# A change to a kernel

A Trainium2 kernel in Tile for eight cores. Each change is traced through the code before it is run; then its result is given, and at the end why.

## The inputs

From the reference program:

~~~python
kernel_name = 'mk_seq_postln_d1_jaxref_r8_4600a5'
~~~

The reference program's inputs, by name, type and shape, before any split over the cores:

~~~text
L0_attn_x: bfloat16 [4, 1024, 256]
L0_attn_wq: bfloat16 [256, 2048]
L0_attn_wk: bfloat16 [256, 512]
L0_attn_wv: bfloat16 [256, 64]
L0_attn_wo: bfloat16 [256, 256]
L0_ffn_in_gamma: bfloat16 [256]
L0_ffn_in_beta: bfloat16 [256]
L0_ffn_agg_w: bfloat16 [256, 256]
L0_ffn_agg_b: bfloat16 [256]
L0_ffn_pn_gamma: bfloat16 [256]
L0_ffn_pn_beta: bfloat16 [256]
L0_ffn_d1_w: bfloat16 [256, 1024]
L0_ffn_d1_b: bfloat16 [1024]
L0_ffn_d2_w: bfloat16 [1024, 256]
L0_ffn_d2_b: bfloat16 [256]
L0_ffn_bc_w: bfloat16 [256, 256]
L0_ffn_bc_b: bfloat16 [256]
L0_ffn_gate_w: bfloat16 [256, 256]
L0_ffn_gate_b: bfloat16 [256]
L0_ffn_out_gamma: bfloat16 [256]
L0_ffn_out_beta: bfloat16 [256]
~~~

## The kernel

This version passes the check below. Lines that stand in the diff are not repeated here, as marked.

~~~python
import ml_dtypes
import numpy as np
import concourse.bass as bass
import concourse.tile as tile
from concourse import mybir
BF = mybir.dt.bfloat16
F32 = mybir.dt.float32
ALU = mybir.AluOpType
ACTF = mybir.ActivationFunctionType
AX = mybir.AxisListType
NEG = -1.0e30
SCALE = 1.0 / np.sqrt(np.float32(128.0))
def input_shard_spec():
    return {"L0_attn_x": (("core_a", "core_b"), None, None)}
def _bf(a):
    return np.ascontiguousarray(np.asarray(a, dtype=np.float32).astype(ml_dtypes.bfloat16))
def _tables():
    inv = (1.0 / 10000.0 ** (np.arange(0, 128, 2).astype(np.float32) / 128)).astype(np.float32)
    pos = np.arange(-64, 1024).astype(np.float32)
    ang = np.outer(inv, pos)
    c = np.repeat(np.cos(ang), 2, axis=0)
    s = np.repeat(np.sin(ang), 2, axis=0)
    s[0::2] *= -1.0
    return c, s
def _mask(rel0, h):
    key = np.arange(128)
    q = np.arange(32)
    q0 = h * 512 + rel0
    j = np.where(key < 96, q0 - 64 + key, key - 96)
    i = q0 + q
    band = (j[:, None] <= i[None, :]) & (j[:, None] > i[None, :] - 64) & (j[:, None] >= 0)
    front = j[:, None] <= i[None, :] - 64
    return np.where(np.where((key < 96)[:, None], band, front), 0.0, NEG)
def kernel(tc, ins, outs):
    nc = tc.nc
    g_ = lambda n: ins["L0_" + n]
# ... lines 37 to 43 stand in the diff
    consts[np.arange(128) ^ 1, 128 + np.arange(128)] = 1.0
    consts[:, 256:288] = _mask(256, 1)
    consts[:, 288:384] = c[:, cols]
    consts[:, 384:480] = s[:, cols]
    hh = np.arange(16)
    consts[:64, 480:496] = (np.arange(64)[:, None] // 16) == (hh[None, :] // 4)
    const_dram = nc.inline_tensor(_bf(consts), name="consts")
    qlast_dram = nc.inline_tensor((np.stack([c[:, -1], s[:, -1]], axis=1) * SCALE).astype(np.float32), name="qlast")
    m0 = np.stack([np.concatenate([_mask(32 * t, h) for t in range(4)], axis=1) for h in range(2)], axis=1)
    mask0_dram = nc.inline_tensor(_bf(m0), name="mask0")
    import contextlib
    with contextlib.ExitStack() as st:
        sb = st.enter_context(tc.sbuf_pool(name="sb", bufs=1))
# ... lines 57 to 144 stand in the diff
            for g in range(4):
                for k in range(2):
                    T.matmul(kc[:, g * 96:(g + 1) * 96], w[:, k, g * 128:(g + 1) * 128], xT[:, k, 576:672], start=k == 0, stop=k == 1)
# ... lines 148 to 154 stand in the diff
        V.tensor_tensor(krc[:], ka[:], kb[:], op=ALU.add)
        qc = psc.tile([128, 64], F32, name="ch")
        for h in range(16):
            for k in range(2):
                T.matmul(qc[:, h:h + 1], wq[:, k, h * 128:(h + 1) * 128], xT[:, k, 671:672], start=k == 0, stop=k == 1)
        ql = sb.tile([128, 16], BF, name="ql")
        V.tensor_copy(ql[:], qc[:, 0:16])
        qa = sb.tile([128, 16], F32, name="qa")
        V.tensor_scalar(qa[:], qc[:, 0:16], qlast[:, 0:1], None, op0=ALU.mult)
        qs_ = psc.tile([128, 64], F32, name="ch")
        T.matmul(qs_[:, 0:16], pswap, ql[:], start=True, stop=True)
        V.scalar_tensor_tensor(
            q80[:].rearrange("p (g r) -> p g r", r=20)[:, :, 0:4],
            qs_[:, 0:16].rearrange("p (g r) -> p g r", r=4), qlast[:, 1:2],
            qa[:].rearrange("p (g r) -> p g r", r=4), op0=ALU.mult, op1=ALU.add)
        vl = psc.tile([96, 64], F32, name="ch")
        for k in range(2):
            T.matmul(vl[:], xT[:, k, 576:672], wv[:, k, :], start=k == 0, stop=k == 1)
        vls = sb.tile([96, 64], BF, name="vls")
        S.copy(vls[:], vl[:])
# ... lines 175 to 185 stand in the diff
        plt = psc.tile([96, 16], BF, name="ch")
        T.transpose(plt[:], plb[:], ident[0:16, 0:16])
        pls = sb.tile([96, 16], BF, name="pls")
        V.tensor_copy(pls[:], plt[:])
        av = psc.tile([64, 16], F32, name="ch")
        T.matmul(av[:], vls[:], pls[:], start=True, stop=True)
        avm = sb.tile([64, 16], F32, name="avm")
        V.tensor_tensor(avm[:], av[:], bmask, op=ALU.mult)
# ... lines 194 to 213 stand in the diff
                    T.matmul(cb[:, m:m + 1], wg[:, k, m * 128:(m + 1) * 128], one1[:], start=k == 0, stop=k == 1)
# ... lines 215 to 372 stand in the diff
            mv = small.tile([128, 2], F32, name="bmv")
            V.bn_aggr(mv[:], bs[:])
            ve = small.tile([128, 1], F32, name="lve")
            V.tensor_scalar(ve[:], mv[:, 1:2], float(eps), None, op0=ALU.add)
# ... lines 377 to 404 stand in the diff
                T.matmul(gt[:], xts[:, k, :], gw[:, k, :], start=False, stop=k == 1)
            th_ = wk2.tile([128, 256], BF, name="th_")
            S.activation(th_[:], gt[:], ACTF.Tanh, scale=0.5)
            oo = wk2.tile([128, 256], BF, name="oo")
# ... lines 409 to 423 stand in the diff
                cc.remote_dma_broadcast_einops(every[:, i, :, :], mine[:, i, :], remote_sem=cc.sems[i], repeat="R p f -> S p R f")
            for i in range(4):
                cc.wait_inc(cc.sems[i], 16, acquire=[every[:, i, :, :]])
        for i in range(4):
            SY.dma_start(out=out_r[i], in_=every[:, i, :, :])
~~~

## The check

Each version is built for the chip and then run in the instruction-level simulator with its race detector on. The run must end, and the outputs must be finite and agree with the reference within bounds. A version can fail by a data race, a semaphore race, a deadlock, NaN or inf, wrong values, a read of memory that it has not written, or a refusal by the build. The simulator fills memory that was never written with NaN and refuses most reads of bytes that still belong to an earlier tile. Tile gives a tile its slot at its first write; tiles of one tag take their slots in the order in which the code first writes them, while other ready work may be reordered; a deadlock over slots is found when the kernel is built. The race detector takes semaphore waits and drains, with what follows from them, as order. Queue order serves between TensorE's matmuls and transposes, except in the row-tile case below; on another engine it does not order a compute instruction's write after an earlier compute instruction's read, whatever the distance. It also counts as data races, when nothing orders them, two engines on one PSUM bank and 32-partition quadrant, reads included; two matmuls from different row tiles of one tiling mode into one bank and quadrant; and two Pool instructions in which different Q7 cores both read or both write the same 16 partitions, the cores being counted from each operand's start partition. A wait on an engine's compute instruction covers its earlier compute instructions. Most reads of SBUF or PSUM bytes last written under another tensor's name are refused, padding included.

## Change 1, to the kernel above

~~~diff
--- before.py
+++ after.py
@@ -37,7 +37,7 @@
     x = g_("attn_x")
     out = outs[0].rearrange("b s d -> (b s) d")
     c, s = _tables()
-    cs_dram = nc.inline_tensor(_bf(np.stack([c, s], axis=1)), name="rope_cs")
+    cs_dram = nc.inline_tensor(_bf(np.stack([c, s, -s], axis=1)), name="rope_cs")
     cols = [*range(64, 96), *range(64 + 960, 64 + 1024)]
     consts = np.zeros((128, 496), np.float32)
     consts[:, 0:128] = np.eye(128)
@@ -57,88 +57,202 @@
         wk2 = st.enter_context(tc.sbuf_pool(name="wk2", bufs=2))
         wk3 = st.enter_context(tc.sbuf_pool(name="wk3", bufs=3))
         small = st.enter_context(tc.sbuf_pool(name="small", bufs=4))
-        psb = st.enter_context(tc.psum_pool(name="psb", bufs=4))
+        psb = st.enter_context(tc.psum_pool(name="psb", bufs=3))
         psm = st.enter_context(tc.psum_pool(name="psm", bufs=2))
-        psc = st.enter_context(tc.psum_pool(name="psc", bufs=2))
+        psc = st.enter_context(tc.psum_pool(name="psc", bufs=3))
         V, S, P, T, SY = nc.vector, nc.scalar, nc.gpsimd, nc.tensor, nc.sync
+        ET = mybir.EngineType
+        st.enter_context(tc.manual_schedule(engines={ET.PE, ET.Activation, ET.DVE, ET.Pool, ET.SP}))
         cst = sb.tile([128, 496], BF, name="cst")
-        S.dma_start(out=cst[:, 0:128], in_=const_dram[:, 0:128])
         ident, pswap, gmask = cst[:, 0:128], cst[:, 128:256], cst[:, 256:288]
         cl, sl, bmask = cst[:, 288:384], cst[:, 384:480], cst[0:64, 480:496]
         xl = sb.tile([64, 256], BF, name="xl")
         xha = sb.tile([64, 256], BF, name="xha")
         xf = sb.tile([32, 256], BF, name="xf")
-        SY.dma_start(out=xl[:], in_=x[0, 960:1024, :])
         wk = sb.tile([128, 2, 512], BF, name="wk")
-        S.dma_start(out=wk[:], in_=g_("attn_wk").rearrange("(k p) n -> p k n", p=128))
-        SY.dma_start(out=xf[:], in_=x[0, 0:32, :])
-        S.dma_start(out=cst[:, 128:496], in_=const_dram[:, 128:496])
         wq = sb.tile([128, 2, 2048], BF, name="wq")
         wq_r = g_("attn_wq").rearrange("(k p) n -> p k n", p=128)
+        xo = sb.tile([128, 4, 256], BF, name="xo")
+        wv = sb.tile([128, 2, 64], BF, name="wv")
+        qlast = sb.tile([128, 2], F32, name="qlast")
+        wo = sb.tile([64, 4, 256], BF, name="wo")
+        vrows = sb.tile([20, 128], BF, name="vrows")
+        aggw = sb.tile([128, 2, 256], BF, name="aggw")
+        cs = sb.tile([128, 3, 576], BF, name="cs")
+        d1w = sb.tile([128, 2, 1024], BF, name="d1w")
+        d2w = sb.tile([128, 8, 256], BF, name="d2w")
+        mask0 = sb.tile([128, 128], BF, name="mask0")
+        bcw = sb.tile([128, 2, 256], BF, name="bcw")
+        gw = sb.tile([128, 2, 256], BF, name="gw")
+        brow = sb.tile([1, 2, 256], BF, name="brow")
+        gb = sb.tile([128, 2, 256], BF, name="gb")
+        kpn = lambda n: g_(n).rearrange("(k p) n -> p k n", p=128)
+        SY.dma_start(out=xl[:], in_=x[0, 960:1024, :])
+        S.dma_start(out=cst[:, 0:128], in_=const_dram[:, 0:128])
+        SY.dma_start(out=wk[:], in_=kpn("attn_wk"))
+        S.dma_start(out=xf[:], in_=x[0, 0:32, :])
         SY.dma_start(out=wq[:, :, 0:1024], in_=wq_r[:, :, 0:1024])
+        S.dma_start(out=cst[:, 128:496], in_=const_dram[:, 128:496])
         S.dma_start(out=wq[:, :, 1024:2048], in_=wq_r[:, :, 1024:2048])
-        pid = SY.partition_id()
-        half = pid % 2
-        xo = sb.tile([128, 4, 256], BF, name="xo")
-        SY.dma_start(out=xo[:], in_=x[0, bass.ds(half * 512, 512), :].rearrange("(i p) d -> p i d", p=128))
-        SY.dma_start(out=xha[:], in_=x[0, 448:512, :])
-        wv = sb.tile([128, 2, 64], BF, name="wv")
-        S.dma_start(out=wv[:], in_=g_("attn_wv").rearrange("(k p) n -> p k n", p=128))
-        qlast = sb.tile([128, 2], F32, name="qlast")
         P.dma_start(out=qlast[:], in_=qlast_dram[:, :])
-        wo = sb.tile([64, 4, 256], BF, name="wo")
-        for g in range(4):
-            P.dma_start(out=wo[g * 16:(g + 1) * 16, :, :], in_=g_("attn_wo")[g * 64:(g + 1) * 64, :].rearrange("(h d) n -> d h n", d=16))
-        vrows = sb.tile([20, 128], BF, name="vrows")
         r0 = 0
         for nm, n in (("agg_b", 2), ("in_gamma", 2), ("in_beta", 2), ("pn_gamma", 2), ("pn_beta", 2), ("d2_b", 2), ("d1_b", 8)):
             P.dma_start(out=vrows[r0:r0 + n, :], in_=g_("ffn_" + nm)[:].rearrange("(r p) -> r p", p=128))
             r0 += n
-        aggw = sb.tile([128, 2, 256], BF, name="aggw")
-        SY.dma_start(out=aggw[:], in_=g_("ffn_agg_w").rearrange("(k p) n -> p k n", p=128))
-        cs = sb.tile([128, 2, 576], BF, name="cs")
+        pid = SY.partition_id()
+        half = pid % 2
+        SY.dma_start(out=xo[:], in_=x[0, bass.ds(half * 512, 512), :].rearrange("(i p) d -> p i d", p=128))
+        S.dma_start(out=wv[:], in_=kpn("attn_wv"))
+        for g in range(4):
+            (SY, S)[g % 2].dma_start(out=wo[g * 16:(g + 1) * 16, :, :], in_=g_("attn_wo")[g * 64:(g + 1) * 64, :].rearrange("(h d) n -> d h n", d=16))
+        SY.dma_start(out=xha[:], in_=x[0, 448:512, :])
+        SY.dma_start(out=aggw[:], in_=kpn("ffn_agg_w"))
+        SY.dma_start(out=d1w[:], in_=kpn("ffn_d1_w"))
         SY.dma_start(out=cs[:], in_=cs_dram[:, :, bass.ds(half * 512, 576)])
-        d1w = sb.tile([128, 2, 1024], BF, name="d1w")
-        SY.dma_start(out=d1w[:], in_=g_("ffn_d1_w").rearrange("(k p) n -> p k n", p=128))
-        d2w = sb.tile([128, 8, 256], BF, name="d2w")
-        SY.dma_start(out=d2w[:], in_=g_("ffn_d2_w").rearrange("(k p) n -> p k n", p=128))
-        mask0 = sb.tile([128, 128], BF, name="mask0")
+        SY.dma_start(out=d2w[:], in_=kpn("ffn_d2_w"))
         SY.dma_start(out=mask0[:], in_=mask0_dram[:, bass.ds(half, 1), :].rearrange("p o n -> p (o n)"))
-        bcw = sb.tile([128, 2, 256], BF, name="bcw")
-        SY.dma_start(out=bcw[:], in_=g_("ffn_bc_w").rearrange("(k p) n -> p k n", p=128))
-        gw = sb.tile([128, 2, 256], BF, name="gw")
-        SY.dma_start(out=gw[:], in_=g_("ffn_gate_w").rearrange("(k p) n -> p k n", p=128))
-        brow = sb.tile([1, 2, 256], BF, name="brow")
         SY.dma_start(out=brow[:, 0, :], in_=g_("ffn_bc_b")[:].unsqueeze(0))
+        SY.dma_start(out=bcw[:], in_=kpn("ffn_bc_w"))
         SY.dma_start(out=brow[:, 1, :], in_=g_("ffn_gate_b")[:].unsqueeze(0))
-        gb = sb.tile([128, 2, 256], BF, name="gb")
+        SY.dma_start(out=gw[:], in_=kpn("ffn_gate_w"))
         SY.dma_start(out=gb[:, 0, :], in_=g_("ffn_out_gamma")[:].unsqueeze(0).to_broadcast([128, 256]))
         SY.dma_start(out=gb[:, 1, :], in_=g_("ffn_out_beta")[:].unsqueeze(0).to_broadcast([128, 256]))
+        mhalf = sb.tile([128, 1], F32, name="mhalf")
+        V.memset(mhalf[:], -0.5)
         onesb = sb.tile([128, 128], BF, name="onesb")
         V.memset(onesb[:], 1.0 / 256.0)
+        monesb = sb.tile([128, 128], BF, name="monesb")
+        V.memset(monesb[:], -1.0 / 256.0)
         onesr = sb.tile([1, 128], BF, name="onesr")
         V.memset(onesr[:], 1.0)
         one1 = sb.tile([128, 1], BF, name="one1")
         V.memset(one1[:], 1.0)
-        mhalf = sb.tile([128, 1], F32, name="mhalf")
-        V.memset(mhalf[:], -0.5)
         q80 = sb.tile([128, 80], BF, name="q80")
         V.memset(q80[:], 0.0)
         vw = sb.tile([128, 16, 4, 17], BF, name="vw")
         V.memset(vw[:, :, :, 16:17], 1.0)
+        warm = sb.tile([1, 4], F32, name="warm")
+        V.memset(warm[:], 0.0)
+        S.activation(warm[:, 1:2], warm[:, 0:1], ACTF.Exp)
         wksw = sb.tile([128, 2, 512], BF, name="wksw")
         wk_p = wk[:].rearrange("p k (n two) -> p k n two", two=2)
         wksw_p = wksw[:].rearrange("p k (n two) -> p k n two", two=2)
-        V.tensor_copy(wksw_p[:, :, :, 0], wk_p[:, :, :, 1])
-        V.tensor_copy(wksw_p[:, :, :, 1], wk_p[:, :, :, 0])
         xT = sb.tile([128, 2, 672], BF, name="xT")
         def rpow(out_, ve_):
             P.tensor_tensor(out_, ve_, mhalf[:], op=ALU.pow)
+        pe_items, act_items, dve_items, pool_items = [], [], [], []
+        def pe(n):
+            for _ in range(n):
+                if pe_items:
+                    act_items.append(pe_items.pop(0)())
+        def ac(n=99):
+            for _ in range(n):
+                if act_items:
+                    f = act_items.pop(0)
+                    if f is not None:
+                        f()
+        def dv(n):
+            for _ in range(n):
+                if dve_items:
+                    dve_items.pop(0)()
+        def po(n):
+            for _ in range(n):
+                if pool_items:
+                    pool_items.pop(0)()
+        def x_item(i):
+            n = 128 if i < 4 else 64
+            src = xo[:, i, :] if i < 4 else xha[:]
+            c0 = 64 + i * 128 if i < 4 else 0
+            def f():
+                tp = psm.tile([128, 2, n], BF, name="mid")
+                for k in range(2):
+                    T.transpose(tp[:, k, :], src[:, k * 128:(k + 1) * 128], ident[0:n, 0:n])
+                return lambda: S.copy(xT[:, :, c0:c0 + n], tp[:])
+            return f
+        kn = [sb.tile([128, 576], BF, name=f"kn{g}") for g in range(4)]
+        ksw = [sb.tile([128, 576], BF, name=f"ksw{g}") for g in range(4)]
+        def k_item(g, v, j):
+            def f():
+                kp = psb.tile([128, 512], F32, name="big")
+                w = (wk, wksw)[v]
+                for k in range(2):
+                    T.matmul(kp[:, 0:288], w[:, k, g * 128:(g + 1) * 128], xT[:, k, j * 288:(j + 1) * 288], start=k == 0, stop=k == 1)
+                return lambda: S.copy((kn, ksw)[v][g][:, j * 288:(j + 1) * 288], kp[:, 0:288])
+            return f
+        vf = sb.tile([128, 4, 16], BF, name="vf")
+        def vf_item():
+            fv = psm.tile([128, 64], F32, name="mid")
+            for k in range(2):
+                T.matmul(fv[96:128, :], xT[:, k, 576:608], wv[:, k, :], start=k == 0, stop=k == 1)
+            return lambda: S.copy(vf[96:128, :, :], fv[96:128, :].rearrange("p (g d) -> p g d", g=4))
+        def v_item(j):
+            def f():
+                vp = psb.tile([128, 512], F32, name="big")
+                for t in range(8):
+                    t0 = (j * 8 + t) * 32
+                    for k in range(2):
+                        T.matmul(vp[0:96, t * 64:(t + 1) * 64], xT[:, k, t0:t0 + 96], wv[:, k, :], start=k == 0, stop=k == 1)
+                return lambda: S.copy(vw[0:96, j * 8:(j + 1) * 8, :, 0:16], vp[0:96, :].rearrange("p (t g d) -> p t g d", t=8, g=4))
+            return f
+        qsb = [sb.tile([128, 4, 512], BF, name=f"qsb{g}") for g in range(4)]
+        def q_item(h):
+            def f():
+                qp = psb.tile([128, 512], F32, name="big")
+                for k in range(2):
+                    T.matmul(qp[:], wq[:, k, h * 128:(h + 1) * 128], xT[:, k, 64:576], start=k == 0, stop=k == 1)
+                return lambda: S.copy(qsb[h // 4][:, h % 4, :], qp[:])
+            return f
+        pe_items += [x_item(i) for i in (4, 0, 1, 2, 3)]
+        for g in range(4):
+            pe_items += [k_item(g, v, j) for v in range(2) for j in range(2)]
+        pe_items += [vf_item, v_item(0), v_item(1)]
+        pe_items += [q_item(h) for h in range(16)]
+        kexp = [[sb.tile([128, 16, 128], BF, name=f"kexp{g}_{v}") for v in range(2)] for g in range(4)]
+        krc = sb.tile([128, 4, 96], BF, name="krc")
+        def k_rope(g, E):
+            ke, kes = kexp[g]
+            def spread(b):
+                return lambda: V.tensor_copy(ke[:, :, b * 32:(b + 1) * 32], kn[g][:, b * 32:b * 32 + 512].rearrange("p (t q) -> p t q", q=32))
+            def last():
+                V.tensor_copy(ke[:, :, 96:128], krc[:, g, 0:32].unsqueeze(1).to_broadcast([128, 16, 32]))
+                SY.dma_start(out=kes[0::2], in_=ke[1::2])
+                SY.dma_start(out=kes[1::2], in_=ke[0::2])
+            return [
+                lambda: E.tensor_tensor(kn[g][:], kn[g][:], cs[:, 0, :], op=ALU.mult),
+                lambda: E.tensor_tensor(ksw[g][:], ksw[g][:], cs[:, 1, :], op=ALU.mult),
+                lambda: E.tensor_tensor(kn[g][:], kn[g][:], ksw[g][:], op=ALU.add),
+            ], [spread(0), spread(1), spread(2), last]
+        qcs = [[sb.tile([128, 2, 4, 128], BF, name=f"qcs{i}_{g}") for g in range(4)] for i in range(4)]
+        def q_rope(i, g, v, E):
+            t0 = 64 + i * 128
+            return lambda: E.tensor_tensor(
+                qcs[i][g][:, v, :, :], qsb[g][:, :, i * 128:(i + 1) * 128],
+                cs[:, 2 * v, t0:t0 + 128].unsqueeze(1).to_broadcast([128, 4, 128]), op=ALU.mult)
+        for g in range(4):
+            E = P if g == 3 else V
+            a, b = k_rope(g, E)
+            if g == 3:
+                pool_items += a
+                kr3 = b
+            else:
+                dve_items += a + b
+        dve_items += kr3
+        dve_items += [lambda: V.tensor_copy(
+            vw[96:128, :, :, 0:16], vf[96:128, :, :].unsqueeze(1).to_broadcast([32, 16, 4, 16]))]
+        for g in range(4):
+            dve_items += [q_rope(0, g, 0, V)]
+            if g % 2:
+                pool_items += [q_rope(0, g, 1, P)]
+            else:
+                dve_items += [q_rope(0, g, 1, V)]
         tp = psm.tile([128, 2, 96], BF, name="mid")
         for k in range(2):
+            T.transpose(tp[:, k, 32:96], xl[:, k * 128:(k + 1) * 128], ident[0:64, 0:64])
+        for k in range(2):
             T.transpose(tp[:, k, 0:32], xf[:, k * 128:(k + 1) * 128], ident[0:32, 0:32])
-            T.transpose(tp[:, k, 32:96], xl[:, k * 128:(k + 1) * 128], ident[0:64, 0:64])
         V.tensor_copy(xT[:, :, 576:672], tp[:])
+        V.tensor_copy(wksw_p[:, :, :, 0], wk_p[:, :, :, 1])
+        V.tensor_copy(wksw_p[:, :, :, 1], wk_p[:, :, :, 0])
         kcs = []
         for v, w in enumerate((wk, wksw)):
             kc = psb.tile([128, 512], F32, name="big")
@@ -148,7 +262,6 @@
             kcs.append(kc)
         ka = sb.tile([128, 4, 96], BF, name="ka")
         kb = sb.tile([128, 4, 96], BF, name="kb")
-        krc = sb.tile([128, 4, 96], BF, name="krc")
         b4 = lambda a: a.unsqueeze(1).to_broadcast([128, 4, 96])
         V.tensor_tensor(ka[:], kcs[0][:, 0:384].rearrange("p (g n) -> p g n", g=4), b4(cl), op=ALU.mult)
         V.tensor_tensor(kb[:], kcs[1][:, 0:384].rearrange("p (g n) -> p g n", g=4), b4(sl), op=ALU.mult)
@@ -175,11 +288,13 @@
         sc = psc.tile([16, 96], F32, name="ch")
         for g in range(4):
             T.matmul(sc[:], q80[:, g * 16:(g + 1) * 16], krc[:, g, :], start=g == 0, stop=g == 3)
+        pe(2)
         mx = sb.tile([16, 1], F32, name="mx")
         V.tensor_reduce(mx[:], sc[:], axis=AX.X, op=ALU.max, negate=True)
         pl = sb.tile([16, 96], F32, name="pl")
         dl = sb.tile([16, 1], F32, name="dl")
         S.activation(pl[:], sc[:], ACTF.Exp, bias=mx[:], accum_out=dl[:])
+        S.activation(warm[:, 2:3], warm[:, 0:1], ACTF.Gelu)
         V.reciprocal(dl[:], dl[:])
         plb = sb.tile([16, 96], BF, name="plb")
         V.tensor_scalar(plb[:], pl[:], dl[:], None, op0=ALU.mult)
@@ -194,20 +309,25 @@
         avr = sb.tile([64, 4], BF, name="avr")
         with nc.allow_low_precision("one nonzero term per sum"):
             V.tensor_reduce(avr[:], avm[:].rearrange("p (g h) -> p h g", g=4), axis=AX.X, op=ALU.add)
+        ac()
+        pe(3)
+        ac()
+        vt = psm.tile([128, 20], BF, name="mid")
+        T.transpose(vt[:], vrows[:], ident[0:20, 0:20])
         yl = psc.tile([128, 2], F32, name="ch")
         for n in range(2):
             for h in range(4):
                 T.matmul(yl[:, n:n + 1], wo[:, h, n * 128:(n + 1) * 128], avr[:, h:h + 1], start=h == 0, stop=h == 3)
-        vt = psm.tile([128, 20], BF, name="mid")
-        T.transpose(vt[:], vrows[:], ident[0:20, 0:20])
         vcol = sb.tile([128, 20], F32, name="vcol")
         V.tensor_copy(vcol[:], vt[:])
         vcb = sb.tile([128, 20], BF, name="vcb")
         V.tensor_copy(vcb[:], vt[:])
-        def fold(w, gam, bet, bias, n, nm):
+        def fold_w(w, gam, n, nm):
             wg = sb.tile([128, 2, n * 128], BF, name="wg" + nm)
             for k in range(2):
                 V.tensor_scalar(wg[:, k, :], w[:, k, :], vcol[:, gam + k:gam + k + 1], None, op0=ALU.mult)
+            return wg
+        def fold_mm(w, wg, bet, n):
             cb = psm.tile([128, 16], F32, name="mid")
             for m in range(n):
                 for k in range(2):
@@ -215,158 +335,114 @@
             for m in range(n):
                 for k in range(2):
                     T.matmul(cb[:, 8 + m:9 + m], w[:, k, m * 128:(m + 1) * 128], vcb[:, bet + k:bet + k + 1], start=k == 0, stop=k == 1)
+            return cb
+        def fold_b(cb, bias, n, nm):
             ncs = sb.tile([128, n], F32, name="ncs" + nm)
             V.tensor_scalar(ncs[:], cb[:, 0:n], -1.0, None, op0=ALU.mult)
             bp = sb.tile([128, n], F32, name="bp" + nm)
             V.tensor_tensor(bp[:], cb[:, 8:8 + n], vcol[:, bias:bias + n], op=ALU.add)
-            return wg, ncs, bp
-        fold_a = fold(aggw, 2, 4, 0, 2, "a")
-        fold_d = fold(d1w, 6, 8, 12, 8, "d")
-        def norm_matmul(src, base, folded, n, e_mul, e_add, out_):
-            wg, ncs, bp = folded
-            z4 = small.tile([128, 2, 2], BF, name="z4")
-            V.tensor_tensor(z4[:, 0, :], src, base, op=ALU.add)
+            return ncs, bp
+        def norm_matmul(z4, wg, n, e_mul, e_add, out_, fold, mid=None, late=None):
+            V.tensor_tensor(z4[:, 1, :], z4[:, 0, :], z4[:, 0, :], op=ALU.mult)
             hp = psc.tile([128, n], F32, name="ch")
-            for m in range(n):
+            def mm(m):
                 for k in range(2):
                     T.matmul(hp[:, m:m + 1], wg[:, k, m * 128:(m + 1) * 128], z4[:, 0, k:k + 1], start=k == 0, stop=k == 1)
-            V.tensor_tensor(z4[:, 1, :], z4[:, 0, :], z4[:, 0, :], op=ALU.mult)
-            sp = psc.tile([128, 2], F32, name="ch")
-            for k in range(2):
-                T.matmul(sp[:], onesb[:], z4[:, :, k], start=k == 0, stop=k == 1)
-            m2 = small.tile([128, 2], F32, name="m2")
-            V.tensor_scalar(m2[:, 0:1], sp[:, 0:1], sp[:, 0:1], None, op0=ALU.mult)
+            for m in range(n // 2):
+                mm(m)
+            sp = psc.tile([128, 4], F32, name="ch")
+            for k in range(2):
+                T.matmul(sp[:, 0:1], onesb[:], z4[:, 0, k:k + 1], start=k == 0, stop=k == 1)
+            for k in range(2):
+                T.matmul(sp[:, 2:4], monesb[:], z4[:, :, k], start=k == 0, stop=k == 1)
+            for m in range(n // 2, n):
+                mm(m)
             ve = small.tile([128, 1], F32, name="ve")
-            V.tensor_scalar(ve[:], sp[:, 1:2], m2[:, 0:1], float(e_add), op0=ALU.subtract, op1=ALU.add)
-            if e_mul != 1.0:
-                V.tensor_scalar(ve[:], sp[:, 1:2], m2[:, 0:1], float(e_mul), op0=ALU.subtract, op1=ALU.mult)
-                V.tensor_scalar(ve[:], ve[:], float(e_add), None, op0=ALU.add)
+            V.tensor_scalar(ve[:], sp[:, 0:1], sp[:, 2:3], sp[:, 3:4], op0=ALU.mult, op1=ALU.subtract)
+            V.tensor_scalar(ve[:], ve[:], float(e_mul), float(e_add), op0=ALU.mult, op1=ALU.add)
             rr = small.tile([128, 1], F32, name="rr")
             rpow(rr[:], ve[:])
-            V.tensor_copy(m2[:, 1:2], sp[:, 0:1])
+            if mid is not None:
+                mid()
+            ncs, bp = fold()
             hm = small.tile([128, n], F32, name="hm%d" % n)
-            V.scalar_tensor_tensor(hm[:], ncs[:], m2[:, 1:2], hp[:], op0=ALU.mult, op1=ALU.add)
+            V.scalar_tensor_tensor(hm[:], ncs[:], sp[:, 0:1], hp[:], op0=ALU.mult, op1=ALU.add)
+            if late is not None:
+                late()
             V.scalar_tensor_tensor(out_, hm[:], rr[:], bp[:], op0=ALU.mult, op1=ALU.add)
+        wga = fold_w(aggw, 2, 2, "a")
+        cba = fold_mm(aggw, wga, 4, 2)
+        z4 = small.tile([128, 2, 2], BF, name="z4")
+        V.tensor_tensor(z4[:, 0, :], yl[:], xT[:, :, 671], op=ALU.add)
         th = small.tile([128, 2], F32, name="th")
-        norm_matmul(yl[:], xT[:, :, 671], fold_a, 2, 1.0 + 1e-6, 1e-11, th[:])
-        zero2 = sb.tile([128, 2], F32, name="zero2")
-        V.memset(zero2[:], 0.0)
-        base, psrc = th, zero2
+        wgd = []
+        def mid_a():
+            pe(4)
+            ac()
+            wgd.append(fold_w(d1w, 6, 8, "d"))
+        norm_matmul(z4, wga, 2, 1.0 + 1e-6, 1e-11, th[:], lambda: fold_b(cba, 0, 2, "a"), mid=mid_a)
+        z4 = small.tile([128, 2, 2], BF, name="z4")
+        V.tensor_copy(z4[:, 0, :], th[:])
+        wgd = wgd[0]
+        cbd = fold_mm(d1w, wgd, 8, 8)
+        fd = []
+        def fold_d():
+            if not fd:
+                fd.append(fold_b(cbd, 12, 8, "d"))
+            return fd[0]
+        base = small.tile([128, 2], F32, name="nb")
         for step in range(4):
             hb = small.tile([128, 8], F32, name="hb")
-            norm_matmul(psrc[:], base[:], fold_d, 8, 1.0, 1e-6, hb[:])
-            nb = small.tile([128, 2], F32, name="nb")
-            V.tensor_tensor(nb[:], psrc[:], base[:], op=ALU.add)
-            V.tensor_tensor(nb[:], nb[:], vcol[:, 10:12], op=ALU.add)
+            def mid_d():
+                pe(5)
+                dv(2)
+                ac()
+                po(1)
+            norm_matmul(z4, wgd, 8, 1.0, 1e-6, hb[:], fold_d, mid=mid_d)
+            V.tensor_tensor(base[:], th[:], vcol[:, 10:12], op=ALU.add)
             hg = small.tile([128, 8], BF, name="hg")
             S.activation(hg[:], hb[:], ACTF.Gelu)
+            dv(3)
             tn = psc.tile([128, 2], F32, name="ch")
             for n in range(2):
                 for m in range(8):
                     T.matmul(tn[:, n:n + 1], d2w[:, m, n * 128:(n + 1) * 128], hg[:, m:m + 1], start=m == 0, stop=m == 7)
-            base, psrc = nb, tn
-        thf = small.tile([128, 2], BF, name="thf")
-        V.tensor_tensor(thf[:], psrc[:], base[:], op=ALU.add)
+            z4 = small.tile([128, 2, 2], BF, name="z4")
+            V.tensor_tensor(z4[:, 0, :], tn[:], base[:], op=ALU.add)
+            if step < 3:
+                th = small.tile([128, 2], F32, name="th")
+                V.tensor_tensor(th[:], tn[:], base[:], op=ALU.add)
+                base = small.tile([128, 2], F32, name="nb")
+        S.activation(warm[:, 3:4], warm[:, 0:1], ACTF.Exp)
         bcp = psc.tile([128, 256], F32, name="ch")
         T.matmul(bcp[:], onesr[:], brow[:, 0, :], start=True, stop=False)
         for k in range(2):
-            T.matmul(bcp[:], thf[:, k:k + 1].to_broadcast([128, 128]), bcw[:, k, :], start=False, stop=k == 1)
+            T.matmul(bcp[:], z4[:, 0, k:k + 1].to_broadcast([128, 128]), bcw[:, k, :], start=False, stop=k == 1)
         bch = sb.tile([128, 256], BF, name="bch")
         V.tensor_scalar(bch[:], bcp[:], 0.5, None, op0=ALU.mult)
-        for i in range(4):
-            tp = psm.tile([128, 2, 128], BF, name="mid")
-            for k in range(2):
-                T.transpose(tp[:, k, :], xo[:, i, k * 128:(k + 1) * 128], ident)
-            S.copy(xT[:, :, 64 + i * 128:192 + i * 128], tp[:])
-        tp = psm.tile([128, 2, 64], BF, name="mid")
-        for k in range(2):
-            T.transpose(tp[:, k, :], xha[:, k * 128:(k + 1) * 128], ident[0:64, 0:64])
-        S.copy(xT[:, :, 0:64], tp[:])
-        def k_group(g):
-            kg = sb.tile([128, 576], BF, name=f"kg{g}")
-            for j in range(2):
-                kp = psb.tile([128, 512], F32, name="big")
-                for k in range(2):
-                    T.matmul(kp[:, 0:288], wk[:, k, g * 128:(g + 1) * 128], xT[:, k, j * 288:(j + 1) * 288], start=k == 0, stop=k == 1)
-                S.copy(kg[:, j * 288:(j + 1) * 288], kp[:, 0:288])
-            ks = sb.tile([128, 576], BF, name=f"ks{g}")
-            SY.dma_start(out=ks[0::2], in_=kg[1::2])
-            SY.dma_start(out=ks[1::2], in_=kg[0::2])
-            return kg, ks
-        def k_rope(g, kg, ks):
-            V.tensor_tensor(kg[:], kg[:], cs[:, 0, :], op=ALU.mult)
-            V.tensor_tensor(ks[:], ks[:], cs[:, 1, :], op=ALU.mult)
-            V.tensor_tensor(kg[:], kg[:], ks[:], op=ALU.add)
-            ke = sb.tile([128, 16, 128], BF, name=f"kexp{g}")
-            for b in range(3):
-                V.tensor_copy(ke[:, :, b * 32:(b + 1) * 32], kg[:, b * 32:b * 32 + 512].rearrange("p (t q) -> p t q", q=32))
-            V.tensor_copy(ke[:, :, 96:128], krc[:, g, 0:32].unsqueeze(1).to_broadcast([128, 16, 32]))
-            return ke
-        def q_group(g):
-            qsb = sb.tile([128, 4, 512], BF, name=f"qsb{g}")
-            for e in range(4):
-                h = g * 4 + e
-                qp = psb.tile([128, 512], F32, name="big")
-                for k in range(2):
-                    T.matmul(qp[:], wq[:, k, h * 128:(h + 1) * 128], xT[:, k, 64:576], start=k == 0, stop=k == 1)
-                S.copy(qsb[:, e, :], qp[:])
-            qsw = sb.tile([128, 4, 512], BF, name=f"qsw{g}")
-            SY.dma_start(out=qsw[0::2], in_=qsb[1::2])
-            SY.dma_start(out=qsw[1::2], in_=qsb[0::2])
-            return qsb, qsw
-        def q_rope(qsb, qsw):
-            cb = cs[:, 0, 64:576].unsqueeze(1).to_broadcast([128, 2, 512])
-            sb_ = cs[:, 1, 64:576].unsqueeze(1).to_broadcast([128, 2, 512])
-            for e in range(2):
-                h2 = slice(e * 2, e * 2 + 2)
-                V.tensor_tensor(qsb[:, h2, :], qsb[:, h2, :], cb, op=ALU.mult)
-                V.tensor_tensor(qsw[:, h2, :], qsw[:, h2, :], sb_, op=ALU.mult)
-                (P if e else V).tensor_tensor(qsb[:, h2, :], qsb[:, h2, :], qsw[:, h2, :], op=ALU.add)
-        kk = [k_group(0)]
-        qq = [q_group(0)]
-        for g in range(1, 4):
-            kk.append(k_group(g))
-            qq.append(q_group(g))
-        fv = psm.tile([128, 64], F32, name="mid")
-        for k in range(2):
-            T.matmul(fv[96:128, :], xT[:, k, 576:608], wv[:, k, :], start=k == 0, stop=k == 1)
-        S.copy(vw[96:128, :, :, 0:16],
-               fv[96:128, :].rearrange("p (g d) -> p g d", g=4).unsqueeze(1).to_broadcast([32, 16, 4, 16]))
-        for j in range(2):
-            vp = psb.tile([128, 512], F32, name="big")
-            for t in range(8):
-                t0 = (j * 8 + t) * 32
-                for k in range(2):
-                    T.matmul(vp[0:96, t * 64:(t + 1) * 64], xT[:, k, t0:t0 + 96], wv[:, k, :], start=k == 0, stop=k == 1)
-            S.copy(vw[0:96, j * 8:(j + 1) * 8, :, 0:16], vp[0:96, :].rearrange("p (t g d) -> p t g d", t=8, g=4))
-        kexp, qr = [], []
-        for g in range(4):
-            kexp.append(k_rope(g, *kk[g]))
-            q_rope(*qq[g])
-            qr.append(qq[g][0])
+        pe(99)
+        ac()
+        dv(99)
+        po(99)
         every = sb.tile([128, 4, 8, 256], BF, name="every")
         mine = sb.tile([128, 4, 256], BF, name="mine")
-        def attend(i):
-            o = psm.tile([128, 4, 4, 17], F32, name="mid")
-            for g in range(4):
-                sp = psb.tile([128, 512], F32, name="big")
-                if i == 0:
-                    mrhs = mask0[:].rearrange("p (t q) -> p t q", q=32).unsqueeze(2).to_broadcast([128, 4, 4, 32])
-                else:
-                    mrhs = gmask.unsqueeze(1).to_broadcast([128, 16, 32])
-                T.matmul(sp[:], ident, mrhs, start=True, stop=False)
-                for t in range(4):
-                    T.matmul(sp[:, t * 128:(t + 1) * 128], kexp[g][:, i * 4 + t, :],
-                             qr[g][:, :, (i * 4 + t) * 32:(i * 4 + t + 1) * 32], start=False, stop=t == 3)
-                pe = wk3.tile([128, 512], BF, name="pe")
-                S.activation(pe[:], sp[:], ACTF.Exp, scale=float(SCALE))
-                for t in range(4):
-                    T.matmul(o[:, t, g, :], pe[:, t * 128:(t + 1) * 128], vw[:, i * 4 + t, g, :], start=True, stop=True)
-            rd = wk2.tile([128, 4, 4, 1], F32, name="rd")
-            V.reciprocal(rd[:], o[:, :, :, 16:17])
-            a = wk2.tile([128, 4, 4, 16], BF, name="a")
-            V.tensor_tensor(a[:], o[:, :, :, 0:16], rd[:].to_broadcast([128, 4, 4, 16]), op=ALU.mult)
-            return a
+        def score(i, g):
+            sp = psb.tile([128, 512], F32, name="big")
+            if i == 0:
+                mrhs = mask0[:].rearrange("p (t q) -> p t q", q=32).unsqueeze(2).to_broadcast([128, 4, 4, 32])
+            else:
+                mrhs = gmask.unsqueeze(1).to_broadcast([128, 16, 32])
+            T.matmul(sp[:], ident, mrhs, start=True, stop=False)
+            for t in range(4):
+                for v in range(2):
+                    T.matmul(sp[:, t * 128:(t + 1) * 128], kexp[g][v][:, i * 4 + t, :],
+                             qcs[i][g][:, v, :, t * 32:(t + 1) * 32], start=False, stop=t == 3 and v == 1)
+            pt = wk3.tile([128, 512], BF, name="pt")
+            S.activation(pt[:], sp[:], ACTF.Exp, scale=float(SCALE))
+            return pt
+        def pv(i, g, pt, o):
+            for t in range(4):
+                T.matmul(o[:, t, g, :], pt[:, t * 128:(t + 1) * 128], vw[:, i * 4 + t, g, :], start=True, stop=True)
         def ln_stats(src, eps):
             bs = small.tile([128, 6], F32, name="bs")
             V.bn_stats(bs[:], src)
@@ -377,28 +453,35 @@
             r = small.tile([128, 1], F32, name="brs")
             rpow(r[:], ve[:])
             return mv[:, 0:1], r[:]
-        def post(i, a):
+        def post(i, o):
+            rd = wk2.tile([128, 4, 4, 1], F32, name="rd")
+            V.reciprocal(rd[:], o[:, :, :, 16:17])
+            a = wk2.tile([128, 4, 4, 16], BF, name="a")
+            V.tensor_tensor(a[:], o[:, :, :, 0:16], rd[:].to_broadcast([128, 4, 4, 16]), op=ALU.mult)
             at = psc.tile([64, 4, 128], BF, name="ch")
             for t in range(4):
                 T.transpose(at[:, t, :], a[:, t, :, :].rearrange("p g d -> p (g d)"), ident)
             ats = wk2.tile([64, 4, 4, 32], BF, name="ats")
             S.copy(ats[:].rearrange("p h t q -> p t h q"), at[:].rearrange("p t (h q) -> p t h q", h=4))
-            y = psm.tile([128, 256], F32, name="mid")
+            yield
+            y = psc.tile([128, 256], F32, name="ch")
             T.matmul(y[:], ident, xo[:, i, :], start=True, stop=False)
             for h in range(4):
                 T.matmul(y[:], ats[:, h, :, :].rearrange("p t q -> p (t q)"), wo[:, h, :], start=False, stop=h == 3)
             m, r = ln_stats(y[:], 1e-5)
+            yield
             x1 = wk3.tile([128, 256], BF, name="x1")
             V.tensor_scalar(x1[:], y[:], m, r, op0=ALU.subtract, op1=ALU.mult)
-            x1p = wk3.tile([128, 256], BF, name="x1p")
-            P.tensor_tensor(x1p[:], x1[:], gb[:, 1, :], op=ALU.add)
-            x1c = wk3.tile([128, 256], BF, name="x1c")
-            P.tensor_tensor(x1c[:], x1[:], bch[:], op=ALU.add)
             xt = psc.tile([128, 2, 128], BF, name="ch")
             for k in range(2):
                 T.transpose(xt[:, k, :], x1[:, k * 128:(k + 1) * 128], ident)
             xts = wk2.tile([128, 2, 128], BF, name="xts")
             S.copy(xts[:], xt[:])
+            x1c = wk3.tile([128, 256], BF, name="x1c")
+            P.tensor_tensor(x1c[:], x1[:], bch[:], op=ALU.add)
+            x1p = wk3.tile([128, 256], BF, name="x1p")
+            P.tensor_tensor(x1p[:], x1[:], gb[:, 1, :], op=ALU.add)
+            yield
             gt = psc.tile([128, 256], F32, name="ch")
             T.matmul(gt[:], onesr[:], brow[:, 1, :], start=True, stop=False)
             for k in range(2):
@@ -409,15 +492,41 @@
             V.tensor_tensor(oo[:], th_[:], bch[:], op=ALU.mult)
             V.tensor_tensor(oo[:], oo[:], x1c[:], op=ALU.add)
             m, r = ln_stats(oo[:], 1e-6)
+            yield
             u = wk2.tile([128, 256], BF, name="u")
             V.tensor_scalar(u[:], oo[:], m, r, op0=ALU.subtract, op1=ALU.mult)
             V.tensor_tensor(u[:], u[:], gb[:, 0, :], op=ALU.mult)
             z3 = wk2.tile([128, 256], BF, name="z3")
             V.tensor_tensor(z3[:], u[:], x1p[:], op=ALU.add)
             m, r = ln_stats(z3[:], 1e-5)
+            yield
             V.tensor_scalar(mine[:, i, :], z3[:], m, r, op0=ALU.subtract, op1=ALU.mult)
+        rope = {i: [q_rope(i, g, v, P if g == 3 else V) for g in range(4) for v in range(2)] for i in range(1, 4)}
+        active = []
+        def advance():
+            for gen in list(active):
+                try:
+                    next(gen)
+                except StopIteration:
+                    active.remove(gen)
         for i in range(4):
-            post(i, attend(i))
+            o = psm.tile([128, 4, 4, 17], F32, name="mid")
+            pts = []
+            for g in range(4):
+                pts.append(score(i, g))
+                if g:
+                    pv(i, g - 1, pts[g - 1], o)
+                if i < 3:
+                    for f in rope[i + 1][g * 2:g * 2 + 2]:
+                        f()
+                if g == 1:
+                    advance()
+                if g == 3:
+                    advance()
+            pv(i, 3, pts[3], o)
+            active.append(post(i, o))
+        while active:
+            advance()
         out_r = out.rearrange("(r i p) d -> i p r d", i=4, p=128)
         with tc.collective(replica_groups=[list(range(8))], shared_outs=[every[:]], sems=4) as cc:
             for i in range(4):
~~~

### Trace

1. Hunks in order.
   - `rope_cs` gains a third plane `-s`; `cs` becomes [128, 3, 576].
   - PSUM pools go from psb 4, psm 2, psc 2 to psb 3, psm 2, psc 3. `manual_schedule` covers PE, Activation, DVE, Pool and SP. Loads are reordered. `monesb` and `warm` are new.
   - New lists `pe_items`, `act_items`, `dve_items`, `pool_items`, with drains `pe`, `ac`, `dv`, `po`. New buffers `kn`, `ksw`, `kexp[g][v]`, `qcs`, `vf`; `krc` is declared earlier.
   - Drains are placed in the last-row chain: `pe(2)`, `ac()`, `pe(3)`, `ac()`.
   - `fold` splits into `fold_w`, `fold_mm`, `fold_b`. `norm_matmul` gets new statistics and `mid`/`late` hooks. The step loop calls `mid_d` and `dv(3)`.
   - Attention splits into `score` and `pv`, with two accumulating halves. `post` becomes a generator, with `y` moved to tag `ch`.

2. Banks: 3 + 2 + 3 = 8, one bank per tile, which fills the 8 banks exactly. The largest outputs are 512 fp32 = 2 KiB (`sp`, `qp`), and `o` takes 4·4·17·4 = 1088 bytes. This closes.

3. Does the `mid` tag lock up under a fixed engine order? Writes come in the order tp(last), x4, x0, x1, x2, x3, vt, cba, cbd, fv, then the `o` tiles. x2 and x3 in `pe(3)` need slots freed by `S.copy` instructions of the two `ac()` calls. Those copies depend only on earlier transposes, so ACT can reach them while PE waits. cba is read in `fold_b` inside the first `norm_matmul`, where `mid_a` draws only `big` items. cbd is read in step 0, where `pe(5)` again draws only `big` items. No cycle appears.

4. Does `big` lock up with three slots? `pe(5)` writes five tiles. The fourth waits for the ACT copy of the first, and that copy sits in the following `ac()`, ahead of that step's Gelu on ACT. ACT needs nothing later on PE at that point. It closes.

5. Statistics: `sp[:, 0]` = mean, `sp[:, 2]` = -mean, `sp[:, 3]` = -E[z²]. `ve` = mean·(-mean) + E[z²], which is the variance. One tensor input comes from PSUM and the other two are pointer scalars; the Trainium skill's PSUM page says pointer scalars do not count against the limit of one PSUM tensor input. This is legal.

6. The lists defer the tracing of writes, so each consumer must be traced after its producer. The producers, by index of k item: `for g in range(4): pe_items += [k_item(g, v, j) for v in range(2) for j in range(2)]` gives g0 = 0..3, g1 = 4..7, g2 = 8..11, g3 = 12..15, where 12 and 13 write `kn[3]` and 14 and 15 write `ksw[3]`. The five x items go in `pe(2)` and `pe(3)`. `mid_a` runs `pe(4)`, k items 0..3. Then in `mid_d`:
   - step 0: `pe(5)` takes 4..8
   - step 1: 9..13
   - step 2: 14, 15, `vf_item`, v0, v1
   - step 3: q items 0..4

   The SBUF writes are traced by `ac()` in the same call.

7. DVE consumers. `mid_d` runs `pe(5); dv(2); ac(); po(1)`, and `dv(3)` follows the Gelu.
   - Step 0: `dv(2)` takes the `kn[0]` and `ksw[0]` multiplies, whose data was written in `mid_a`. `dv(3)` takes the add and two spreads.
   - Step 1: `dv(2)` takes the third spread and `last` for g0. `dv(3)` takes the three g1 operations, with items 4..7 written in step 0.
   - Step 2: `dv(2)` takes two g1 spreads. `dv(3)` takes the third spread, `last`, and the `kn[2]` multiply, whose items 8 and 9 were written in steps 0 and 1.
   - Step 3: `dv(2)` takes the `ksw[2]` multiply and the add, with items 10 and 11 written in step 1.

   The DVE side is in order for these trips.

8. Pool consumers. `E = P if g == 3 else V`, and `pool_items += a` for g = 3 is the first thing put in that list; `q_rope(0, 1, 1, P)` and `q_rope(0, 3, 1, P)` come after. So the pops are:
   - step 0 `po(1)`: `E.tensor_tensor(kn[3][:], kn[3][:], cs[:, 0, :], op=ALU.mult)`
   - step 1: the `ksw[3]` multiply
   - step 2: the add
   - step 3: the first `q_rope`

   Question: is `kn[3]` written before step 0's `po(1)`? By step 6, the k items traced through the `ac()` of step 0 are 0..8. `kn[3]` needs 12 and 13, which are popped in step 1.

9. Can anything else write `kn[3]` earlier? The name `kn` is written only in `k_item`'s copy and in `k_rope`. `ac()` drains only entries that `pe` appended, so it cannot trace item 12 early. `norm_matmul` calls `mid()` once per step, and `mid_a` holds no `po`. Nothing was popped from `pe_items` beyond 2 + 3 + 4 + 5 = 14 entries, namely 5 x items and 9 k items. So Pool's step 0 multiply reads 128 × 576 elements of `kn[3]` that no instruction before it in the trace writes. The in-place output of that same instruction would be the first write.

10. Can scheduling rescue it? The ACT copies of items 12 and 13 are traced later, so against this multiply they are writes after a read and a write. Tile's dependency tracking keeps them behind it, and no dependency points the other way.

11. The second pop repeats the fault. Step 1's Pool multiply reads `ksw[3]`, whose items 14 and 15 come in step 2. Later ACT copies overwrite both buffers with unrotated projections, and step 2's add sums them without cos or sin. If the reads went through, group 3's keys would be wrong but finite. That comes after the unwritten read.

12. Remaining places. `kr3` is drained at `dv(99)`, after Pool's add of step 2. The q items finish at `pe(99)` with `ac()` before `dv(99)`. However, Pool's step 3 pop `q_rope(0, 1, 1, P)` reads `qsb[1]`, filled by q items 4..7, while step 3 traces only q items 0..4, so heads 5..7 are also unwritten there. In `score`, the first masking matmul starts the bank and the last of eight stops it, so the accumulation is in order.

13. Forecast: every schedule meets the Pool multiply on `kn[3]` in step 0, before its producers exist. It reads a tile never written, ahead of the similar reads of `ksw[3]` and `qsb[1]` and ahead of any wrong output. NaN from the filled memory, or wrong values, are the next possible labels; the refusal of an unwritten read is the expected first failure.

Verdict before the run: it reads memory that it has not written, or goes out of bounds (chance of passing: 3 in 100).

### Result

The version read memory that it had not written, or went out of bounds.

~~~text
concourse.bass_interp.WorkerFailure: Worker process crashed during simulation: 1 (exit code 1), 2 (exit code 1), 3 (exit code 1), 4 (exit code 1), 5 (exit code 1), 6 (exit code 1), 7 (exit code 1), 8 (exit code 1)
Worker 1 raised RuntimeError: Attempt to read data for sbuf tensor kn3_194 (id: 39) accessed memory that's uninitialized
(The other workers' errors are in this exception's `raised`, and on stderr.)
~~~

## Trying a fix

Steps 8 and 9 found it: `kn3` is `kn[3]`, first read by step 0's `po(1)`, before items 12 and 13 exist. Steps 11 and 12 name the same slip for `ksw[3]` and `qsb[1]`. Pool's three `k_rope` operations belong after step 2's `ac()`, its `q_rope` items after `pe(99)`.

~~~diff
--- before.py
+++ after.py
@@ -398,5 +398,6 @@
                 dv(2)
                 ac()
-                po(1)
+                if step == 2:
+                    po(3)
             norm_matmul(z4, wgd, 8, 1.0, 1e-6, hb[:], fold_d, mid=mid_d)
             V.tensor_tensor(base[:], th[:], vcol[:, 10:12], op=ALU.add)
~~~

Through step 2's `ac()` the k items 0 to 15 are traced, so both multiplies and the add read written tiles. The add still precedes `kr3` in `dv(99)`, and the two Pool `q_rope` items wait for `po(99)`, after all q copies. Pool waits only on ACT copies that stand before step 2's Gelu, so no new cycle appears. The remaining risk is a second fault in the attention part, which the crash hid. Chance of passing: 84 in 100.

The patched version passed the check.

The pass confirms that Pool's pops came before their producers; the patched version was not run on a chip. The patch cures the order. In place of one Pool pop in each of the four steps it makes three in step 2. `if step: po(1)` would suit the counts too, with one pop in each of steps 1 to 3, untested; so the `kn[3]` multiply need only stand after step 1's `ac()`, not step 2's. "Pool waits only on ACT copies" is too narrow: the multiplies also read `cs`, which a DMA on SY loads.

## Why change 1 failed

The rule comes from the check: bytes must be written before they are read. With deferred lists, the order of the pops is the order in which reads and writes are traced.

Before the change, the `k_group` calls traced all copies of the keys before `kexp.append(k_rope(g, *kk[g]))` traced a rotation.

A chip would be harmed too (not run). Each buffer's copies land after the Pool multiply of that buffer, so step 2's add sums unrotated projections and group 3's keys are wrong.

The trace in hindsight. The forecast was right. Steps 8 and 9 decided it and hold. The message settles the doubt of step 13 over the label: the refusal of the unwritten read came first.

The later reads named in steps 11 and 12 were not reached by the failing run, but they follow from the code. The patched version has neither: it pops the `ksw[3]` multiply in step 2, after that step's `ac()`, and the reads of `qsb[1]` in `po(99)`. Its pass does not test either slip alone.

To carry over. When work is put into per-engine lists popped at fixed counts, count for each list, at each pop, whether the producing copies have already been emitted. Do it for the short list too, whose head may belong to the last group produced.
